# A change to a kernel

A Trainium2 kernel in raw Bass. Each change is traced through the code before it is run; then its result is given, and at the end why.

## The kernel

This version passes the check below. Parts that the changes do not touch are left out, as marked.

~~~python
from contextlib import ExitStack
import concourse.bass as bass
from concourse import mybir
F32 = mybir.dt.float32
BF16 = mybir.dt.bfloat16
U32 = mybir.dt.uint32
I32 = mybir.dt.int32
ALU = mybir.AluOpType
ACT = mybir.ActivationFunctionType
AX = mybir.AxisListType.X
P = 128
B, SEQ, D = 8, 256, 256
TILES = B * SEQ // P
SPARE = 4
KC = D // P
CTX = 77
H, HD, PAD = 16, 16, 32
# ... lines 18 to 29 left out
PACKS = {
# ... lines 31 to 45 left out
ROWS = {
# ... lines 47 to 72 left out
    at, out = 0, {}
# ... lines 74 to 79 left out
class SignalPool:
# ... lines 81 to 89 left out
    def lanes(self, name, n):
        sems = self.sems.setdefault(name, [])
        while len(sems) < n:
            sems.append(self.ctx.enter_context(self.nc.semaphore(f"{name}_{len(sems)}")))
# ... lines 94 to 96 left out
    def __init__(self, pool, stage, trips, lanes, ahead=(), **per):
        self.stage, self.trips, self.lanes, self.per = stage, trips, lanes, per
        at = {n: pool.called(stage, n) for n in per}
        self.sems = {n: pool.lanes(at[n], lanes) for n in per}
        self.before = [(sem, value) for n in ("done", "zT") if n in pool.sems
                       for sem, value in zip(pool.sems[n], pool.raised[n]) if value]
# ... lines 103 to 106 left out
        self.ends = [pool.raised["done"][lane] for lane in (0, 1)]
    def up(self, name, lane=0):
        return self.sems[name][lane], 1
    def at(self, name, lane, trip, n):
        k = self.per[name]
        assert n <= k, (self.stage, name, n, k)
        return self.sems[name][lane], trip * k + (self.base[name][lane] + n)
class Chain:
    def __init__(self, eng, sig, lane, trip, name="dve_step"):
        self.eng, self.sig, self.lane, self.trip, self.name, self.n = eng, sig, lane, trip, name, 0
    def link(self, ins):
        self.n += 1
        ins.then_inc(*self.sig.up(self.name, self.lane))
        self.eng.wait_ge(*self.sig.at(self.name, self.lane, self.trip, self.n))
    def close(self):
        assert self.n == self.sig.per[self.name], (self.sig.stage, self.n)
# ... lines 123 to 126 left out
    def __init__(self, tensor, size, at=0):
        self.tensor, self.size, self.at = tensor, size, at
# ... lines 129 to 157 left out
def w_of(k, stage, name, rows=None):
    at, n = k.pack[stage][name]
    ap = k.slot[stage][:, at:at + n]
    return ap if rows is None else ap.rearrange("p (r n) -> p r n", r=rows)
def row_of(k, stage, name):
    at, n = k.rows[stage][name]
    return k.rowslot[stage][0:1, at:at + n]
def spread_of(k, stage, name):
    at, n = k.spread[stage][name]
    return k.slot[stage][:, at:at + n]
def col_of(k, name, c=0, parts=P):
    at, _ = k.colpos[name]
    return k.cols[0:parts, at + c:at + c + 1]
def scalar_of(k, name, parts=P):
# ... lines 172 to 174 left out
    at, n = k.maskpos[name]
# ... lines 176 to 200 left out
def norms_plan(k, stage, split=0):
    earlier = STAGES[STAGES.index(stage) - 1]
    fresh = 0 if earlier in k.stats_ready else {"L0_attn": TILES, "L3_attn": 2}.get(stage, 4)
    return Bag(sig=Signals(k.signals, stage, 1, 1, dve_step=2 + (fresh > 0) + RSQRT_STEPS,
                           **({"n_step": 2 + RSQRT_STEPS} if split else {})),
               fresh=fresh, ready=k.stats_ready.get(earlier), split=split)
def stats_vector(k, dve, sig, lane, trip, lanes=2):
# ... lines 208 to 214 left out
    ch = Chain(dve, s.sig, 0, 0)
# ... lines 216 to 230 left out
def norms_part_vector(k, dve, s, part):
    v = k.nc.vector
    first, last = (0, s.split) if part == 0 else (s.split, TILES)
    ch = Chain(dve, s.sig, 0, 0, "n_step" if part else "dve_step")
    sem, value = s.ready
    dve.wait_ge(sem, value - (TILES - last) // 2)
    hold(k, dve, "vector")
    for t in range(first, last):
        ins = v.bn_aggr(k.norm[:, t, :], k.stats[:, 6 * (SPARE + t):6 * (SPARE + t + 1)])
    ch.link(ins)
    var = k.var[:, first:last]
    ch.link(v.tensor_scalar(var, k.norm[:, first:last, 1:2].rearrange("p t o -> p (t o)"), LN_EPS, None, ALU.add))
    rsqrt(k, ch.link, k.rstd[:, first:last], var, k.newton[:, first:last])
    ch.close()
# ... lines 245 to 272 left out
def zT_tensor(k, pe, sig, trip, bufs, at=1):
# ... lines 274 to 276 left out
def zT_scalar(k, act, sig, trip, bufs, at=1):
# ... lines 278 to 287 left out
LO, HI = 0, 4
# ... lines 289 to 303 left out
    return Bag(stage=st, z=[c.take(2, D) for _ in range(zs)], zT=c.take(KC, SEQ), qT=[c.take(KC, SEQ) for _ in (0, 1)],
               kT=[c.take(KC, keys) for _ in (0, 1)], v=[c.take(1 + causal, H, VW) for _ in (0, 1)],
               m=c.take(2, 4, 4), rest=c.take(2, 4, 4), parts=c.take(2, 4, PAD, dt=BF16), mT=c.take(SEQ, dt=BF16),
               prob=(late or c).take(4, 4 * SEQ), prob1=(late or c).take(4, 512 * causal),
               raw=(late or c).take(4, SEQ), rec=(late or c).take(2, H), o=(late or c).take(2, D))
def keys_of(s, u):
    return s.kT[u.at][:, :, 0:2 * (SEQ if u.a.causal else CTX)]
def after(eng, s, u, name, i=1):
    if u is not None:
        eng.wait_ge(*s.sig.at(u.a.p + name, 0, u.n, i))
def group(i):
    return slice(PAD * i, PAD * (i + 1))
def x_at(k, n):
    return k.xs[:, SPARE + 2 * n:SPARE + 2 * n + 2, :]
# ... lines 318 to 368 left out
    done = s.sig.up(u.a.p + "part")
# ... lines 370 to 377 left out
def turn_tops_tensor(k, pe, s, u, b, at=0):
# ... lines 379 to 384 left out
def turn_tops_scalar(k, act, s, u, b, at=0):
# ... lines 386 to 435 left out
        at = j % 2 * SEQ
# ... lines 437 to 450 left out
def pair_back_tensor(k, pe, s, u, b=LO):
    after(pe, s, u, "raw", 2)
    for t in (0, 1):
        for j in range(4):
            ins = k.nc.tensor.transpose(k.ps[:, b + t, j * P:(j + 1) * P], s.raw[:, j, t * P:(t + 1) * P],
                                        k.ident[:, :])
    ins.then_inc(*s.sig.up(u.a.p + "back_ps"))
def mean_vector(k, dve, s, u, b=LO):
    v = k.nc.vector
    back = k.ps[:, b:b + 2, :].rearrange("p t (h e) -> p t h e", e=PAD)
    after(dve, s, u, "back_ps")
    v.reciprocal(s.rec, back[:, :, :, HD]).then_inc(*s.sig.up(u.a.p + "rec"))
    after(dve, s, u, "rec")
    v.tensor_tensor(s.o.rearrange("p t (h e) -> p t h e", e=HD), back[:, :, :, 0:HD],
                    s.rec.unsqueeze(3).broadcast_to([P, 2, H, HD]), ALU.mult).then_inc(*s.sig.up(u.a.p + "o"))
def turn_tensor(k, src, out):
    for c in range(KC):
        for t in (0, 1):
            ins = k.nc.tensor.transpose(out[:, (2 * c + t) * P:(2 * c + t + 1) * P], src[:, t, c * P:(c + 1) * P],
                                        k.ident[:, :])
    return ins
def flat(tile):
    return tile.rearrange("p c t -> p (c t)")
# ... lines 474 to 537 left out
def token_out_tensor(k, s, src, w, b, kc=KC):
    for t in (0, 1):
        ins = proj_token(k, k.ps[:, b, t * D:(t + 1) * D], src, t * P, w, None, kc)
    return ins
def batch_stats_vector(k, dve, s, n):
    dve.wait_ge(*s.sig.at("done", 0, n, 1))
    hold(k, dve, "vector")
    for t in (2 * n, 2 * n + 1):
        ins = k.nc.vector.bn_stats(k.stats[:, 6 * (SPARE + t):6 * (SPARE + t + 1)], k.xs[:, SPARE + t, :])
    ins.then_inc(*s.sig.up("stats"))
# ... lines 548 to 564 left out
    at = lambda i: steps[i] if 0 <= i < len(steps) else None
    return at(p), at(p - 1), at(p - 2), at(p + 1), at(p + 2)
def turned_plan(k, st):
    c, late = Carve(k.arena, k.arena_size, UPPER), Carve(k.arena, k.arena_size)
    s = narrow_buffers(c, st, False, late=late)
    s.oT, s.norms = late.take(KC, SEQ), norms_plan(k, st, READY)
    a = narrow("", False)
    s.steps = [step(a, n, n) for n in range(B)]
    s.sig = Signals(k.signals, st, B, 1, z=1, zT_ps=1, zT=1, oT_ps=1, oT=1, out_ps=1, biased=1, done=1, stats=1,
                    **narrow_signals(a))
# ... lines 575 to 578 left out
        now, last, older, soon, _ = neighbours(s.steps, p)
# ... lines 580 to 605 left out
            turn_tensor(k, s.o, k.ps[:, 2, :]).then_inc(*s.sig.up("oT_ps"))
# ... lines 607 to 624 left out
        now, last, _, soon, _ = neighbours(s.steps, p)
# ... lines 626 to 647 left out
        now, last, _, soon, later = neighbours(s.steps, p)
# ... lines 649 to 672 left out
def round_first_vector(k, link, u, power, near):
    v = k.nc.vector
    link(v.tensor_scalar(power.bitcast(U32), u.bitcast(U32), 0x7F800000, None, ALU.bitwise_and))
    link(v.tensor_scalar(power, power, 2.0 ** -6, 1.5 * 2.0 ** 20, ALU.max, ALU.mult))
    link(v.tensor_tensor(near, u, power, ALU.add))
    link(v.tensor_tensor(near, near, power, ALU.subtract))
def round_last_vector(k, link, power, near, out):
    v = k.nc.vector
    link(v.tensor_tensor(power, near, near, ALU.mult))
    link(v.tensor_scalar(power, power, 448.0 ** 2, BIG, ALU.is_gt, ALU.mult))
    link(v.tensor_scalar(power, power, BIG, 0.0, ALU.mult, ALU.mult))
    return v.tensor_tensor(out, power, near, ALU.add)
# ... lines 685 to 714 left out
def fp8_times(s):
    cross = [u for u in s.steps if not u.a.causal]
    last = len(s.steps)
    quant = {6 + 2 * n: cross[n] for n in range(B - 3)} | {last - 1 + i: cross[B - 3 + i] for i in range(3)}
    early = {5 + 2 * n: cross[n] for n in range(B - 3)}
    late = {last - 2 + i: cross[B - 3 + i] for i in range(3)}
    return quant, early, late
def fp8_kernel_vector(k, s, ch, part):
# ... lines 723 to 729 left out
    else:
        ch.link(v.tensor_tensor(f.scale, scalar_of(k, "s_in"), scalar_of(k, "s_k"), ALU.mult))
        round_last_vector(k, ch.link, f.power, f.near, flat(f.kernel)).then_inc(*s.ready.up("f_kernel"))
        ch.close()
def fp8_turn_tensor(k, pe, s, u, b=3):
    experts(pe, s, u, "z")
    turn_tensor(k, s.f.z, k.ps[:, b, :]).then_inc(*s.sig.up("f_zT_ps"))
def fp8_turn_scalar(k, act, s, u, b=3):
    experts(act, s, u, "zT_ps")
    k.nc.scalar.activation(flat(s.f.zb), k.ps[:, b, :], ACT.Copy).then_inc(*s.sig.up("f_zT"))
def fp8_products_tensor(k, pe, s, u, before, b=2):
    if before is not None:
        after(pe, s, before, "done")
    experts(pe, s, u, "q")
    pe.wait_ge(*s.ready.at("f_kernel", 0, 0, 1))
    for t in (0, 1):
        ins = proj_token(k, k.ps[:, b, t * D:(t + 1) * D], s.f.q, t * P, s.f.kernel)
    ins.then_inc(*s.sig.up("f_out_ps"))
def fp8_over_vector(k, dve, s, u, ch):
    if u.n == 0:
        dve.wait_ge(*s.ready.at("f_kernel", 0, 0, 1))
    experts(dve, s, u, "zT")
    over(k, ch.link, s.f.u, flat(s.f.zb), s.f, 0)
def fp8_done_vector(k, dve, s, u, b=2):
    v, f, x = k.nc.vector, s.f, x_at(k, u.n)
    experts(dve, s, u, "out_ps")
    v.tensor_scalar(flat(f.y), k.ps[:, b, :], f.scale, None, ALU.mult).then_inc(*s.sig.up("f_scaled"))
    experts(dve, s, u, "scaled")
    v.tensor_tensor(f.y, f.y, k.fp8_bias.unsqueeze(1).broadcast_to([P, 2, D]), ALU.add).then_inc(*s.sig.up("f_shifted"))
# ... lines 759 to 764 stand in the diff
    dve.wait_ge(*s.sig.at("biased", 0, u.n, 1))
    k.nc.vector.tensor_tensor(x, x, k.ps[:, b, :].rearrange("p (t d) -> p t d", t=2), ALU.add)\
        .then_inc(*s.sig.up("c_done"))
def turned_two_plan(k):
# ... lines 769 to 772 left out
    s.oT, s.hT, s.norms = c.take(KC, SEQ), hT, norms_plan(k, st)
# ... lines 774 to 777 left out
    s.steps = [step(kind, n, p) for p, (kind, n) in enumerate(order)]
    s.sig = Signals(k.signals, st, B, 1, oT_ps=1, oT=1, hT_ps=1, hT=1, c_oT_ps=1, c_oT=1, out_ps=1, biased=1, c_done=1,
                    done=1, stats=1, **narrow_signals(a), **narrow_signals(b), **fp8_signals())
    s.ready = Signals(k.signals, st, 1, 1, f_prep=27, f_kernel=1)
    k.stats_ready["L1_ffn"] = s.sig.at("stats", 0, B - 1, 1)
    return s
def L1_xattn_tensor(k, pe, s):
    enter(k, pe, s.sig)
    first = s.steps[0]
    quant, _, _ = fp8_times(s)
# ... lines 788 to 791 left out
    ends, one = len(s.steps) - 1, s.ahead
    for p in range(ends + 1):
        now, last, older, soon, _ = neighbours(s.steps, p)
# ... lines 795 to 798 left out
        if p == ends:
            pe.wait_ge(*one.sig.at("qk", 0, 0, 1))
        if p in quant:
            fp8_turn_tensor(k, pe, s, quant[p])
# ... lines 803 to 805 left out
            pair_scores_tensor(k, pe, s, now, last, 1)
        if older and older.a.causal:
# ... lines 808 to 814 stand in the diff
        elif soon:
# ... lines 816 to 818 left out
        if last:
            pair_back_tensor(k, pe, s, last)
        if now:
            if soon and soon.a.causal:
                after(pe, s, soon, "zT")
            if p in quant:
# ... lines 825 to 832 left out
        elif soon:
            if last:
                after(pe, s, last, "o")
                after(pe, s, soon, "kv")
                turn_tensor(k, s.o, k.ps[:, 2, :]).then_inc(*s.sig.up(last.a.p + "oT_ps"))
            pe.wait_ge(*s.sig.at("hT", 0, soon.n, 1))
            query_tensor(k, s, soon, s.hT[soon.n % 2], 3)
        if now:
# ... lines 841 to 846 stand in the diff
            turn_tensor(k, s.o, k.ps[:, 2, :]).then_inc(*s.sig.up(last.a.p + "oT_ps"))
        if now and not now.a.causal:
            pair_outputs_tensor(k, pe, s, now, last, 0)
        if p == ends - 1:
            after(pe, s, soon, "q")
            step_z_tensor(k, pe, one, 0, 3)
# ... lines 853 to 858 left out
        elif last:
            token_out_tensor(k, s, s.oT, w_of(k, s.stage, "wo2", KC), 2).then_inc(*s.sig.up("out_ps"))
        if now and now.a.causal:
            turned_scores_tensor(k, pe, s, now, 2)
        if p == ends - 1:
            pe.wait_ge(*k.loaded["L2_attn"])
            step_qk_tensor(k, pe, one, 0, 3)
        if p == ends:
            pe.wait_ge(*one.sig.at("qk", 0, 1, 1))
            step_v_tensor(k, pe, one, 0, 3)
            pair_outputs_tensor(k, pe, s, now, last, 1)
        if p in quant:
# ... lines 871 to 876 stand in the diff
    query_scalar(k, act, s, s.steps[0], 3)
    quant, _, _ = fp8_times(s)
    ends, one = len(s.steps) - 1, s.ahead
    for p in range(ends + 1):
# ... lines 881 to 886 stand in the diff
            turned_z_scalar(k, act, s, soon, 3)
# ... lines 888 to 890 left out
        if p == ends:
            step_z_scalar(k, act, one, 1, 3)
# ... lines 893 to 896 left out
        if p == ends:
# ... lines 898 to 903 stand in the diff
            pair_raw_scalar(k, act, s, now, 0)
        if p == ends - 1:
            step_z_scalar(k, act, one, 0, 3)
            step_qk_scalar(k, act, one, 0, 3)
# ... lines 908 to 913 stand in the diff
                ins = k.nc.scalar.activation(s.hT[last.n % 2][:, c, :], k.ps[:, 2, c * SEQ:(c + 1) * SEQ],
# ... lines 915 to 920 left out
def L1_xattn_vector(k, dve, s):
    enter(k, dve, s.sig)
    constants_vector(k, s)
    norms_vector(k, dve, s.norms)
# ... lines 925 to 929 left out
    quant, early, late = fp8_times(s)
    prep = Chain(dve, s.ready, 0, 0, "f_prep")
# ... lines 932 to 943 stand in the diff
            pair_tops_vector(k, dve, s, now, 1)
        if soon and not soon.a.causal:
            context_kv_vector(k, dve, s, soon, 2)
        if now and now.a.causal:
            if soon.a.causal:
                own_k_vector(k, dve, s, soon, 2)
# ... lines 950 to 955 stand in the diff
        if last:
            mean_vector(k, dve, s, last)
# ... lines 958 to 961 left out
        if p in early:
            for i in range(10):
                expert_norm_vector(k, dve, s, early[p], i)
        if p == ends:
            for i in range(5):
# ... lines 967 to 979 stand in the diff
            expert_z_vector(k, dve, s, early[p])
        if 2 <= p <= 4:
            fp8_kernel_vector(k, s, prep, p - 2)
        if p in quant:
            round_last_vector(k, ch.link, s.f.power, s.f.near, flat(s.f.q)).then_inc(*s.sig.up("f_q"))
# ... lines 985 to 997 stand in the diff
            for t in (0, 1):
                step_z_vector(k, dve, one, 0, t)
            k.nc.vector.tensor_scalar(one.seen, mask_of(k, "keyC")[:, 0:P], 0.0, BIG, ALU.is_ge, ALU.mult)\
                .then_inc(*one.ready.up("seen"))
def L1_xattn_gpsimd(k, pool, s):
# ... lines 1003 to 1008 stand in the diff
    c = Carve(k.arena, k.arena_size)
    s = Bag(stage="L0_xattn", norms=norms_plan(k, "L0_xattn"), z=[c.take(2, D) for _ in (0, 1)], zT=c.take(KC, SEQ),
            qT=[c.take(KC, SEQ) for _ in (0, 1)], kT=[c.take(KC, 2 * CTX) for _ in (0, 1)],
            v=[c.take(1, H, VW) for _ in (0, 1)], left=[c.take(4, 4 * CTX) for _ in (0, 1)],
            top=c.take(2, 16, 8), later=c.take(16, 8), rest=c.take(2, 4, 4), drop=[c.take(4, 4 * CTX, dt=BF16) for _ in (0, 1)],
            parts=c.take(2, 4, PAD, dt=BF16), mT=c.take(SEQ, dt=BF16), prob=c.take(4, 4 * SEQ), raw=c.take(4, SEQ),
# ... lines 1015 to 1022 left out
    s.steps = [step(a, n, n) for n in range(B)]
# ... lines 1024 to 1028 left out
    s.sig = Signals(k.signals, "L0_xattn", B, 1, done=1, stats=1, **{"x_" + name: i for name, i in x.items()},
                    **{"f_" + name: i for name, i in f.items()})
    k.stats_ready["L0_ffn"] = s.sig.at("stats", 0, B - 1, 1)
    return s
def experts(eng, s, u, name, i=1):
    eng.wait_ge(*s.sig.at("f_" + name, 0, u.n, i))
# ... lines 1035 to 1041 left out
def left_scalar(k, act, s, u, t):
    after(act, s, u, "s_ps", t + 1)
    k.nc.scalar.activation(s.left[t], k.ps[:, HI:HI + 4, 0:4 * CTX], ACT.Copy).then_inc(*s.sig.up("x_left"))
def drop_scalar(k, act, s, u, t):
    after(act, s, u, "cut", 8 * (t + 1))
    k.nc.scalar.activation(s.drop[t], s.left[t], ACT.Relu, bias=s.big).then_inc(*s.sig.up("x_drop"))
# ... lines 1048 to 1055 left out
    done = s.sig.up("x_part")
# ... lines 1057 to 1074 left out
        j, at = 2 * r + ab, ab * SEQ
# ... lines 1076 to 1086 left out
def context_kv_scalar(k, act, s, u, b, first):
    after(act, s, u, "kv_ps")
    if first:
        src = cut(k.ps[:, b, 0:2 * P], chunk=KC)
        for c in range(KC):
            for ab in (0, 1):
                ins = k.nc.scalar.activation(s.kT[u.at][:, c, ab * CTX:(ab + 1) * CTX], src[:, c, 0:CTX], ACT.Identity,
                                             scale=col_of(k, "halves", ab), bias=s.kb[:, c, ab:ab + 1])
# ... lines 1095 to 1107 left out
        at = 2 * u.n + t
# ... lines 1109 to 1165 left out
        now, last, older, soon, _ = neighbours(s.steps, n)
# ... lines 1167 to 1223 left out
def expert_gated_scalar(k, act, s, u, j):
# ... lines 1225 to 1229 left out
    else:
        for e in (0, 1):
            ins = k.nc.scalar.activation(f.h3[i][:, e * EH:(e + 1) * EH], h[:, e * EH:(e + 1) * EH], ACT.Copy,
                                         scale=f.gate[:, t, 2 * g + e:2 * g + e + 1])
# ... lines 1234 to 1250 left out
        now, last, _, soon, _ = neighbours(s.steps, n)
# ... lines 1252 to 1293 left out
def expert_norm_vector(k, dve, s, u, i):
    v, f, t, y, n = k.nc.vector, s.f, s.f.t, s.f.rstd, s.f.var
    done = s.sig.up("f_norm")
# ... lines 1297 to 1316 left out
def expert_z_vector(k, dve, s, u):
    experts(dve, s, u, "norm", 13)
    hold(k, dve, "vector")
    for t in (0, 1):
        ins = k.nc.vector.tensor_scalar(s.f.z[:, t, :], k.xs[:, SPARE + 2 * u.n + t, :], s.f.mv[:, t, 0:1],
                                        s.f.rstd[:, t:t + 1], ALU.subtract, ALU.mult)
    ins.then_inc(*s.sig.up("f_z"))
# ... lines 1324 to 1326 left out
    link = s.sig.up("f_step")
# ... lines 1328 to 1378 left out
    _, last, older, _, _ = neighbours(s.steps, n)
# ... lines 1380 to 1391 left out
    if last and at in GATES_AT:
# ... lines 1393 to 1399 left out
    at, _ = k.colpos["L0_xattn_bk"]
# ... lines 1401 to 1434 left out
    for at in range(256):
# ... lines 1436 to 1452 left out
        now, last, _, soon, later = neighbours(s.steps, n)
# ... lines 1454 to 1465 left out
            k.nc.gpsimd.tensor_tensor(x, x, s.f.out, ALU.add).then_inc(*s.sig.up("done"))
# ... lines 1467 to 1490 left out
    s.x1T, s.f, s.st, s.norms = c.take(KC, SEQ), c.take(FF // P, SEQ), [c.take(22), c.take(22)], norms_plan(k, st)
    a = narrow("", True)
    s.steps = [step(a, n, n) for n in range(B)]
    s.sig = Signals(k.signals, st, B, 1, inner=15, x1=1, x1b=1, x1T_ps=1, x1T=1, f_ps=2, f=2, out_ps=1, sum=1,
                    outer=14, biased=1, done=1, stats=1, **narrow_signals(a))
# ... lines 1496 to 1500 left out
    ch = Chain(dve, s.sig, 0, u.n, "inner")
# ... lines 1502 to 1513 left out
    ch = Chain(dve, s.sig, 0, u.n, "outer")
# ... lines 1515 to 1544 left out
        now, last, older, soon, _ = neighbours(s.steps, p)
# ... lines 1546 to 1591 left out
        now, last, older, soon, _ = neighbours(s.steps, p)
# ... lines 1593 to 1622 left out
        now, last, older, soon, later = neighbours(s.steps, p)
# ... lines 1624 to 1653 left out
PARTS = 3
# ... lines 1655 to 1657 left out
def width_one_plan(k):
# ... lines 1659 to 1661 left out
    s = Bag(stage=st, z=c.take(2, D), zT=[c.take(KC, SEQ) for _ in two], parts=c.take(PARTS, 3, SEQ, dt=BF16),
# ... lines 1663 to 1665 left out
            blank=[u.take(8 * SEQ) for u in (c, low)], raw=low.take(SEQ), o=low.take(2, NH1), rec=mid.take(2, NH1),
# ... lines 1667 to 1670 left out
    s.sig = Signals(k.signals, st, B, 1, z=1, zT_ps=1, zT=1, qk_ps=1, qk=1, v_ps=1, v=1, put=2, parts=PARTS, s_ps=GROUPS,
                    prob=GROUPS, first=GROUPS, second=GROUPS, pv=GROUPS, raw=1, back_ps=1, rec=1, o=1, oT_ps=1, oT=1,
                    out_ps=1, done=1, stats=1, split=5)
    s.ready = Signals(k.signals, st, 1, 1, ones=1, seen=1, zeros=1, values=1, blank=1)
# ... lines 1675 to 1679 left out
def window_bank(n):
    return 6 + (n + 1) % 2
# ... lines 1682 to 1720 left out
def group_prob_scalar(k, act, s, n, g):
    at = n * GROUPS + g
# ... lines 1723 to 1726 left out
    k.nc.scalar.activation(s.prob[at % PROBS], k.ps[:, base:base + 3, :].rearrange("p b f -> p (b f)"), ACT.Exp,
                           scale=NH1 ** -0.5).then_inc(*s.sig.up("prob"))
# ... lines 1729 to 1740 left out
def group_values_tensor(k, pe, s, n, g):
# ... lines 1742 to 1744 left out
    if g == 0 and n + 1 < B:
        pe.wait_ge(*s.sig.at("qk", 0, n + 1, 1))
# ... lines 1747 to 1757 left out
def step_z_tensor(k, pe, s, n, b):
    pe.wait_ge(*s.sig.at("z", 0, n, 1))
    if n >= 2:
        pe.wait_ge(*s.sig.at("v", 0, n - 1, 1))
    turn_tensor(k, s.z, k.ps[:, b, :]).then_inc(*s.sig.up("zT_ps"))
def step_qk_tensor(k, pe, s, n, b):
    pe.wait_ge(*s.sig.at("zT", 0, n, 1))
    for i in (0, 1):
        ins = proj_feature(k, k.ps[0:NH1, b, i * SEQ:(i + 1) * SEQ], w_of(k, s.stage, "wqkv", KC), s.zT[n % 2],
                           i * NH1, NH1)
    ins.then_inc(*s.sig.up("qk_ps"))
def step_v_tensor(k, pe, s, n, b):
    pe.wait_ge(*s.sig.at("zT", 0, n, 1))
    for t in (0, 1):
        ins = proj_token(k, k.ps[:, b, t * NH1:(t + 1) * NH1], s.zT[n % 2], t * P,
                         w_of(k, s.stage, "wqkv", KC)[:, :, 2 * NH1:3 * NH1])
    ins.then_inc(*s.sig.up("v_ps"))
def sums_back_tensor(k, pe, s, n, b):
    pe.wait_ge(*s.sig.at("raw", 0, n, 1))
    for t in (0, 1):
        ins = k.nc.tensor.transpose(k.ps[:, b, t * P:(t + 1) * P], s.raw[:, t * P:(t + 1) * P], k.ident[:, :])
    ins.then_inc(*s.sig.up("back_ps"))
def means_turn_tensor(k, pe, s, n, b):
# ... lines 1781 to 1783 left out
    ins.then_inc(*s.sig.up("oT_ps"))
def means_out_tensor(k, pe, s, n, b):
    pe.wait_ge(*s.sig.at("oT", 0, n, 1))
    for t in (0, 1):
# ... lines 1788 to 1795 stand in the diff
            if n == 0 and g == 0:
                pe.wait_ge(*s.sig.at("v", 0, 0, 1))
            if n == 0 and g == 1:
                after(pe, x, left, "raw", 2)
                pe.wait_ge(*x.sig.at("f_scaled", 0, B - 3, 1))
            if n < B:
# ... lines 1802 to 1844 stand in the diff
                    pe.wait_ge(*s.sig.at("qk", 0, soon, 1))
# ... lines 1846 to 1856 left out
def step_z_scalar(k, act, s, n, b):
    act.wait_ge(*s.sig.at("zT_ps", 0, n, 1))
# ... lines 1859 to 1872 stand in the diff
            if n < B:
                group_prob_scalar(k, act, s, n, g)
# ... lines 1875 to 1887 stand in the diff
            if g == 13 and n:
                act.wait_ge(*s.sig.at("oT_ps", 0, last, 1))
                k.nc.scalar.activation(s.oT[0:NH1], k.ps[0:NH1, tail_bank(n), 0:SEQ], ACT.Copy)\
                    .then_inc(*s.sig.up("oT"))
    query_scalar(k, act, s.ahead, s.ahead.steps[0], 3)
def step_z_vector(k, dve, s, n, t):
    if n and t == 0:
        dve.wait_ge(*s.sig.at("zT_ps", 0, n - 1, 1))
    hold(k, dve, "vector")
    at = 2 * n + t
    ins = k.nc.vector.tensor_scalar(s.z[:, t, :], k.xs[:, SPARE + at, :], k.norm[:, at, 0:1], k.rstd[:, at:at + 1],
                                    ALU.subtract, ALU.mult)
    if t:
        ins.then_inc(*s.sig.up("z"))
def step_qk_vector(k, dve, s, n, b):
    v = k.nc.vector
    dve.wait_ge(*s.sig.at("qk_ps", 0, n, 1))
    if n:
        dve.wait_ge(*s.sig.at("parts", 0, n - 1, PARTS))
    v.tensor_copy(s.qkm[0:NH1, 0:2, :], cut(k.ps[0:NH1, b, :], c=2)).then_inc(*s.sig.up("qk"))
def step_bound_vector(k, dve, s, n, i):
    v, done = k.nc.vector, s.sig.up("split")
    q, key, out = (s.qkm[0:NH1, j, :] for j in range(3))
    kmax, kmin = s.kmax[0:NH1], s.kmin[0:NH1]
    if i == 0:
        dve.wait_ge(*s.sig.at("qk", 0, n, 1))
        v.tensor_tensor_scan(kmax, key, key, -BIG, ALU.max, ALU.max)
    elif i == 1:
        v.tensor_tensor_scan(kmin, key, key, BIG, ALU.min, ALU.min).then_inc(*done)
    elif i == 2:
        dve.wait_ge(*s.sig.at("split", 0, n, 1))
        v.scalar_tensor_tensor(kmax, q, -1.0, kmax, ALU.mult, ALU.mult)
    elif i == 3:
        v.scalar_tensor_tensor(kmin, q, -1.0, kmin, ALU.mult, ALU.mult).then_inc(*done)
    else:
        dve.wait_ge(*s.sig.at("split", 0, n, 2))
        v.tensor_tensor(out, kmax, kmin, ALU.min).then_inc(*done)
def step_split_vector(k, dve, s, n, i):
    v, done, part = k.nc.vector, s.sig.up("split"), s.sig.up("parts")
    x, rest, parts = s.qkm[0:NH1], s.rest[0:NH1], s.parts[0:NH1]
    if i == 0:
# ... lines 1929 to 1931 left out
        v.tensor_copy(parts[:, 0], x).then_inc(*part)
    elif i == 1:
        dve.wait_ge(*s.sig.at("parts", 0, n, 1))
        v.tensor_tensor(rest, x, parts[:, 0], ALU.subtract).then_inc(*done)
    elif i == 2:
        dve.wait_ge(*s.sig.at("split", 0, n, 4))
        v.tensor_copy(parts[:, 1], rest).then_inc(*part)
    elif i == 3:
        dve.wait_ge(*s.sig.at("parts", 0, n, 2))
        v.tensor_tensor(rest, rest, parts[:, 1], ALU.subtract).then_inc(*done)
    else:
        dve.wait_ge(*s.sig.at("split", 0, n, 5))
        v.tensor_copy(parts[:, 2], rest).then_inc(*part)
# ... lines 1945 to 1947 left out
    at = v1.rearrange("p t (u g) e -> p t u (g e)", u=4)
# ... lines 1949 to 1958 left out
def means_done_vector(k, dve, s, n, b):
    x = x_at(k, n)
    dve.wait_ge(*s.sig.at("out_ps", 0, n, 1))
# ... lines 1962 to 2037 stand in the diff
            if n == B - 1 and g == 10:
# ... lines 2039 to 2045 left out
            if g == 12 and n:
# ... lines 2047 to 2053 stand in the diff
def one_stats_vector(k, dve, s, n, t):
    dve.wait_ge(*s.sig.at("done", 0, n, 1))
# ... lines 2056 to 2060 left out
def put_vector(k, dve, s, n, half):
    dve.wait_ge(*s.sig.at("v", 0, n, 1))
    if n:
        dve.wait_ge(*s.sig.at("pv", 0, n - 1, 8 * (half + 1)))
    else:
        dve.wait_ge(*s.ready.at("values", 0, 0, 1))
# ... lines 2067 to 2086 stand in the diff
    c = Carve(k.arena, k.arena_size)
    front, back = k.xs[:, 0:SPARE, :], k.xs[:, SPARE + TILES:, :]
    s = Bag(stage="L0_attn", norms=norms_plan(k, "L0_attn"), zT_all=c.take(KC, B * SEQ + MEM),
# ... lines 2090 to 2140 left out
def window_zT_tensor(k, pe, s, u):
# ... lines 2142 to 2144 left out
    turn_tensor(k, s.z[u.n % 2], k.ps[:, 0, :]).then_inc(*u.sig.up("zT_ps"))
# ... lines 2146 to 3646 left out
def build(nc, a):
    ctx = ExitStack()
    with ctx:
# ... lines 3650 to 3692 left out
        sem = lambda name: ctx.enter_context(nc.semaphore(name))
# ... lines 3694 to 3947 left out
~~~

## The check

Each version is built for the chip and then run in the instruction-level simulator with its race detector on. The run must end, and the outputs must be finite and agree with the reference within bounds. A version can fail by a data race, a semaphore race, a deadlock, NaN or inf, wrong values, a read of memory that it has not written, or a refusal by the build. The simulator fills memory that was never written with NaN and refuses most reads of bytes that still belong to an earlier tile. The race detector takes semaphore waits and drains, with what follows from them, as order. Queue order serves between TensorE's matmuls and transposes, except in the row-tile case below; on another engine it does not order a compute instruction's write after an earlier compute instruction's read, whatever the distance. It also counts as data races, when nothing orders them, two engines on one PSUM bank and 32-partition quadrant, reads included; two matmuls from different row tiles of one tiling mode into one bank and quadrant; and two Pool instructions in which different Q7 cores both read or both write the same 16 partitions, the cores being counted from each operand's start partition. A wait on an engine's compute instruction covers its earlier compute instructions. Most reads of SBUF or PSUM bytes last written under another tensor's name are refused, padding included.

## Change 1, to the kernel above

~~~diff
--- before.py
+++ after.py
@@ -759,6 +759,16 @@
     experts(dve, s, u, "shifted")
     v.tensor_tensor(x, x, f.y, ALU.add).then_inc(*s.sig.up("done"))
     batch_stats_vector(k, dve, s, u.n)
+def fp8_scaled_scalar(k, act, s, u, b=2):
+    experts(act, s, u, "out_ps")
+    act.wait_ge(*s.sig.at("done", 0, u.n - 1, 1))
+    k.nc.scalar.activation(flat(s.f.y), k.ps[:, b, :], ACT.Copy, scale=s.f.scale).then_inc(*s.sig.up("f_scaled"))
+def fp8_done_gpsimd(k, pool, s, u):
+    p, y, x = k.nc.gpsimd, s.f.y, x_at(k, u.n)
+    experts(pool, s, u, "scaled")
+    p.tensor_tensor(y, y, k.fp8_bias.unsqueeze(1).broadcast_to([P, 2, D]), ALU.add).then_inc(*s.sig.up("f_shifted"))
+    experts(pool, s, u, "shifted")
+    p.tensor_tensor(x, x, y, ALU.add).then_inc(*s.sig.up("done"))
 def cross_done_vector(k, dve, s, u, b=2):
     x = x_at(k, u.n)
     dve.wait_ge(*s.sig.at("out_ps", 0, u.n, 1))
@@ -808,7 +818,7 @@
             pe.wait_ge(*s.sig.at("hT", 0, older.n, 1))
         elif older:
             after(pe, s, older, "done")
-        if p - 1 in quant:
+        if p - 1 in quant and p < ends:
             experts(pe, s, quant[p - 1], "scaled")
         if soon and soon.a.causal:
             own_k_tensor(k, pe, s, soon, 2)
@@ -841,6 +851,7 @@
             turned_scores_tensor(k, pe, s, now, 1)
         if p == ends:
             step_qk_tensor(k, pe, one, 1, 3)
+            experts(pe, s, quant[p - 1], "scaled")
         if last and (soon is None or soon.a.causal):
             after(pe, s, last, "o")
             after(pe, s, soon, "kv")
@@ -871,6 +882,9 @@
             fp8_products_tensor(k, pe, s, quant[p], last)
         if now and now.a.causal:
             pair_outputs_tensor(k, pe, s, now, last, 0)
+def turned_mean_scalar(k, act, s, u, b):
+    after(act, s, u, "oT_ps")
+    k.nc.scalar.activation(flat(s.oT), k.ps[:, b, :], ACT.Copy).then_inc(*s.sig.up(u.a.p + "oT"))
 def L1_xattn_scalar(k, act, s):
     enter(k, act, s.sig)
     turned_z_scalar(k, act, s, s.steps[0], 3)
@@ -881,6 +895,8 @@
         now, last, _, soon, _ = neighbours(s.steps, p)
         if last:
             pair_raw_scalar(k, act, s, last, 1)
+        if p == ends:
+            fp8_scaled_scalar(k, act, s, quant[p - 1])
         if p in quant:
             fp8_turn_scalar(k, act, s, quant[p])
         if soon and soon.a.causal:
@@ -898,6 +914,8 @@
             act.wait_ge(*one.ready.at("ones", 0, 0, 1))
             for i in range(PARTS):
                 rows_of_part(k, one, act, 0, i, "q")
+            turned_mean_scalar(k, act, s, last, 2)
+            step_qk_scalar(k, act, one, 1, 3)
         if now and now.a.causal and not (last and last.a.causal):
             turned_probs_scalar(k, act, s, now, 2)
         if now and not now.a.causal:
@@ -908,6 +926,7 @@
         if p == ends:
             step_v_scalar(k, act, one, 0, 3)
             pair_raw_scalar(k, act, s, now, 1)
+            fp8_scaled_scalar(k, act, s, quant[p])
         if last and last.a.causal:
             act.wait_ge(*s.sig.at("hT_ps", 0, last.n, 1))
             for c in range(KC):
@@ -932,12 +951,9 @@
     ends, one = len(s.steps) - 1, s.ahead
     for p in range(ends + 1):
         now, last, _, soon, later = neighbours(s.steps, p)
-        if p == ends:
-            for t in (0, 1):
-                step_z_vector(k, dve, one, 1, t)
         if now:
             pair_tops_vector(k, dve, s, now, 0)
-        if p in quant:
+        if p in quant and p < ends:
             ch = Chain(dve, s.sig, 0, quant[p].n, "f_step")
             fp8_over_vector(k, dve, s, quant[p], ch)
         if now:
@@ -950,6 +966,9 @@
             pair_tops_vector(k, dve, s, now, 2)
         if now:
             split_tops_vector(k, dve, s, now)
+        if p == ends:
+            for t in (0, 1):
+                step_z_vector(k, dve, one, 1, t)
         if soon and soon.a.causal:
             if not now.a.causal:
                 own_k_vector(k, dve, s, soon, 2)
@@ -967,13 +986,13 @@
                 step_bound_vector(k, dve, one, 0, i)
             for i in range(5):
                 step_split_vector(k, dve, one, 0, i)
+            ch = Chain(dve, s.sig, 0, quant[p].n, "f_step")
+            fp8_over_vector(k, dve, s, quant[p], ch)
         if p in quant:
             round_first_vector(k, ch.link, s.f.u, s.f.power, s.f.near)
-        if last:
+        if last and p < ends:
             after(dve, s, last, "oT_ps")
             k.nc.vector.tensor_copy(flat(s.oT), k.ps[:, 2, :]).then_inc(*s.sig.up(last.a.p + "oT"))
-        if p == ends:
-            step_qk_vector(k, dve, one, 1, 3)
         if p in early:
             for i in range(10, 13):
                 expert_norm_vector(k, dve, s, early[p], i)
@@ -985,13 +1004,11 @@
             ch.close()
         if last and not last.a.causal:
             cross_done_vector(k, dve, s, last)
-        if p == ends:
-            fp8_done_vector(k, dve, s, quant[p])
-        if p in late:
+        if p in late and p < ends:
             for i in range(13):
                 expert_norm_vector(k, dve, s, late[p], i)
             expert_z_vector(k, dve, s, late[p])
-        if p in quant and p < ends:
+        if p in quant and p < ends - 1:
             fp8_done_vector(k, dve, s, quant[p])
         if p == ends - 2:
             norms_part_vector(k, dve, one.norms, 0)
@@ -1003,6 +1020,8 @@
     enter(k, pool, s.sig)
     for n in range(B):
         bias_gpsimd(k, pool, s, n, "z", "bo2")
+    one_rows_gpsimd(k, s.ahead)
+    fp8_done_gpsimd(k, pool, s, s.steps[-4])
 CHUNKS = 10
 PAIRS_E = E_ALL // 2
 def selected_plan(k):
@@ -1788,8 +1807,44 @@
         ins = products(k, k.ps[:, b, t * D:(t + 1) * D],
                        [(s.oT[0:NH1, t * P:(t + 1) * P], w_of(k, s.stage, "wout")[0:NH1, :])])
     ins.then_inc(*s.sig.up("out_ps"))
+def opening_tensor(k, pe, s, x, n, g):
+    older, left = x.steps[-2], x.steps[-1]
+    if n == 0:
+        if g == 0:
+            pair_back_tensor(k, pe, x, left, 6)
+        if g == 2:
+            after(pe, x, left, "o")
+            turn_tensor(k, x.o, k.ps[:, 7, :]).then_inc(*x.sig.up("c_oT_ps"))
+        if g == 4:
+            after(pe, x, left, "oT")
+            token_out_tensor(k, x, x.oT, w_of(k, x.stage, "wo2", KC), 7).then_inc(*x.sig.up("out_ps"))
+        if g == 6:
+            after(pe, x, left, "done")
+            fp8_turn_tensor(k, pe, x, older, 7)
+        if g == 8:
+            experts(pe, x, older, "zT")
+            step_v_tensor(k, pe, s, 1, 7)
+        if g == 11:
+            step_z_tensor(k, pe, s, 2, 7)
+        if g == 13:
+            step_qk_tensor(k, pe, s, 2, 7)
+        if g == 15:
+            pe.wait_ge(*s.sig.at("qk", 0, 2, 1))
+            fp8_turn_tensor(k, pe, x, left, 7)
+    else:
+        if g == 6:
+            pe.wait_ge(*s.sig.at("zT", 0, 3, 1))
+            fp8_products_tensor(k, pe, x, older, None, 6)
+        if g == 8:
+            experts(pe, x, older, "scaled")
+            step_qk_tensor(k, pe, s, 3, 6)
+        if g == 14:
+            pe.wait_ge(*s.sig.at("oT", 0, 0, 1))
+            fp8_products_tensor(k, pe, x, left, None, 6)
+        if g == 15:
+            experts(pe, x, left, "scaled")
 def L2_attn_tensor(k, pe, s):
-    x, older, left = s.behind, s.behind.steps[-2], s.behind.steps[-1]
+    x, left = s.behind, s.behind.steps[-1]
     for n in range(B + 1):
         b, last, soon = window_bank(n), n - 1, n + 2
         for g in range(GROUPS):
@@ -1802,43 +1857,20 @@
                 group_scores_tensor(k, pe, s, n, g)
             at = n * GROUPS + g - LAG
             if at == GROUPS:
-                experts(pe, x, older, "scaled")
+                experts(pe, x, left, "zT")
             if 0 <= at < B * GROUPS:
                 group_values_tensor(k, pe, s, at // GROUPS, at % GROUPS)
             if n == B and g == LAG:
                 pe.wait_ge(*k.loaded["L2_xattn"])
                 context_kv_tensor(k, pe, s.ahead, s.ahead.steps[0], 2)
-            if n == 0 and g == 0:
-                pair_back_tensor(k, pe, x, left, 6)
-            if n == 0 and g == 2:
-                after(pe, x, left, "o")
-                fp8_turn_tensor(k, pe, x, older, 7)
-            if n == 0 and g == 3:
-                experts(pe, x, older, "zT")
-                turn_tensor(k, x.o, k.ps[:, 7, :]).then_inc(*x.sig.up("c_oT_ps"))
-            if n == 0 and g == 6:
-                after(pe, x, left, "oT")
-                token_out_tensor(k, x, x.oT, w_of(k, x.stage, "wo2", KC), 7).then_inc(*x.sig.up("out_ps"))
-            if n == 0 and g == 8:
-                after(pe, x, left, "done")
-            if n == 0 and g == 14:
-                pe.wait_ge(*s.sig.at("qk", 0, soon, 1))
-                fp8_turn_tensor(k, pe, x, left, 7)
-            if n == 1 and g == 0:
-                experts(pe, x, left, "zT")
-                fp8_products_tensor(k, pe, x, older, None, 7)
-            if n == 1 and g == 14:
-                pe.wait_ge(*s.sig.at("oT", 0, last, 1))
-                fp8_products_tensor(k, pe, x, left, None, 6)
-            if n == 1 and g == 15:
-                experts(pe, x, left, "scaled")
-            if g == (4 if n else 8) and n + 1 < B:
-                if n:
-                    pe.wait_ge(*s.sig.at("raw", 0, last, 1))
+            if n < 2:
+                opening_tensor(k, pe, s, x, n, g)
+            if n >= 1 and g == 4 and n + 1 < B:
+                pe.wait_ge(*s.sig.at("raw", 0, last, 1))
                 step_v_tensor(k, pe, s, n + 1, b)
-            if g == (5 if n else 9) and soon < B:
+            if n >= 1 and g == 5 and soon < B:
                 step_z_tensor(k, pe, s, soon, b)
-            if g == (7 if n else 11) and soon < B:
+            if n >= 2 and g == 7 and soon < B:
                 step_qk_tensor(k, pe, s, soon, b)
             if g == 10 and n:
                 if soon < B:
@@ -1859,14 +1891,38 @@
     k.nc.scalar.activation(flat(s.zT[n % 2]), k.ps[:, b, :], ACT.Copy).then_inc(*s.sig.up("zT"))
 def step_qk_scalar(k, act, s, n, b):
     act.wait_ge(*s.sig.at("qk_ps", 0, n, 1))
+    if n:
+        act.wait_ge(*s.sig.at("parts", 0, n - 1, PARTS))
     k.nc.scalar.activation(s.qkm[0:NH1, 0:2, :], cut(k.ps[0:NH1, b, :], c=2), ACT.Copy).then_inc(*s.sig.up("qk"))
 def step_v_scalar(k, act, s, n, b):
     act.wait_ge(*s.sig.at("v_ps", 0, n, 1))
     if n >= 2:
         act.wait_ge(*s.sig.at("put", 0, n - 2, 2))
     k.nc.scalar.activation(s.v[n % 2], cut(k.ps[:, b, 0:2 * NH1], t=2), ACT.Copy).then_inc(*s.sig.up("v"))
+def opening_scalar(k, act, s, x, n, g):
+    older, left = x.steps[-2], x.steps[-1]
+    if n == 0:
+        if g == 3:
+            turned_mean_scalar(k, act, x, left, 7)
+        if g == 6:
+            fp8_turn_scalar(k, act, x, older, 7)
+        if g == 8:
+            step_v_scalar(k, act, s, 1, 7)
+        if g == 11:
+            step_z_scalar(k, act, s, 2, 7)
+        if g == 13:
+            step_qk_scalar(k, act, s, 2, 7)
+        if g == 15:
+            fp8_turn_scalar(k, act, x, left, 7)
+    else:
+        if g == 6:
+            fp8_scaled_scalar(k, act, x, older, 6)
+        if g == 8:
+            step_qk_scalar(k, act, s, 3, 6)
+        if g == 14:
+            fp8_scaled_scalar(k, act, x, left, 6)
 def L2_attn_scalar(k, act, s):
-    x, older, left = s.behind, s.behind.steps[-2], s.behind.steps[-1]
+    x = s.behind
     for n in range(B + 1):
         b, last, soon = window_bank(n), n - 1, n + 2
         for g in range(GROUPS):
@@ -1875,13 +1931,11 @@
             if g == 3 and n:
                 act.wait_ge(*s.sig.at("pv", 0, last, GROUPS))
                 k.nc.scalar.activation(s.raw, k.ps[:, b, 0:SEQ], ACT.Copy).then_inc(*s.sig.up("raw"))
-            if n == 0 and g == 2:
-                fp8_turn_scalar(k, act, x, older, 7)
-            if n == 0 and g == 14:
-                fp8_turn_scalar(k, act, x, left, 7)
-            if g == (4 if n else 8) and n + 1 < B:
+            if n < 2:
+                opening_scalar(k, act, s, x, n, g)
+            if n >= 1 and g == 4 and n + 1 < B:
                 step_v_scalar(k, act, s, n + 1, b)
-            if g == (5 if n else 9) and soon < B:
+            if n >= 1 and g == 5 and soon < B:
                 step_z_scalar(k, act, s, soon, b)
             if n == B and g == 11:
                 turned_z_scalar(k, act, s.ahead, s.ahead.steps[0], 3)
@@ -1962,76 +2016,122 @@
     k.nc.vector.tensor_tensor(x, x, k.ps[:, b, :].rearrange("p (t d) -> p t d", t=2), ALU.add)\
         .then_inc(*s.sig.up("done"))
 BOUND_AT = (9, 10, 13, 13, 14)
-BOUND_LATE = (13, 13, 14, 14, 14)
+def opening_vector(k, dve, s, x, n, g):
+    older, left, f = x.steps[-2], x.steps[-1], x.f
+    if n == 0:
+        if g == 0:
+            put_vector(k, dve, s, 0, 0)
+            batch_stats_vector(k, dve, x, B - 4)
+        if g == 1:
+            mean_vector(k, dve, x, left, 6)
+        if g == 2:
+            put_vector(k, dve, s, 0, 1)
+            for i in range(0, 4):
+                expert_norm_vector(k, dve, x, older, i)
+        if g == 3:
+            for i in range(4, 10):
+                expert_norm_vector(k, dve, x, older, i)
+        if g == 4:
+            for i in range(10, 13):
+                expert_norm_vector(k, dve, x, older, i)
+            expert_z_vector(k, dve, x, older)
+        if g == 5:
+            for i in (0, 1):
+                step_bound_vector(k, dve, s, 1, i)
+            cross_done_vector(k, dve, x, left, 7)
+        if g == 6:
+            for i in (2, 3, 4):
+                step_bound_vector(k, dve, s, 1, i)
+        if g in (7, 8):
+            for i in (2 * g - 14, 2 * g - 13):
+                step_split_vector(k, dve, s, 1, i)
+        if g == 9:
+            step_split_vector(k, dve, s, 1, 4)
+            for t in (0, 1):
+                step_z_vector(k, dve, s, 2, t)
+        if g == 10:
+            s.over_six = Chain(dve, x.sig, 0, older.n, "f_step")
+            fp8_over_vector(k, dve, x, older, s.over_six)
+        if g == 11:
+            for i in range(0, 4):
+                expert_norm_vector(k, dve, x, left, i)
+        if g == 12:
+            for i in range(4, 10):
+                expert_norm_vector(k, dve, x, left, i)
+        if g == 13:
+            for i in range(10, 13):
+                expert_norm_vector(k, dve, x, left, i)
+            expert_z_vector(k, dve, x, left)
+        if g == 14:
+            round_first_vector(k, s.over_six.link, f.u, f.power, f.near)
+        if g == 15:
+            for t in (0, 1):
+                step_z_vector(k, dve, s, 3, t)
+            batch_stats_vector(k, dve, x, B - 3)
+    else:
+        if g == 0:
+            for i in (0, 1):
+                step_bound_vector(k, dve, s, 2, i)
+        if g == 1:
+            for i in (2, 3, 4):
+                step_bound_vector(k, dve, s, 2, i)
+        if g == 2:
+            round_last_vector(k, s.over_six.link, f.power, f.near, flat(f.q)).then_inc(*x.sig.up("f_q"))
+            s.over_six.close()
+        if g in (3, 4):
+            for i in (2 * g - 6, 2 * g - 5):
+                step_split_vector(k, dve, s, 2, i)
+        if g == 5:
+            step_split_vector(k, dve, s, 2, 4)
+        if g == 6:
+            s.over_seven = Chain(dve, x.sig, 0, left.n, "f_step")
+            fp8_over_vector(k, dve, x, left, s.over_seven)
+        if g == 8:
+            round_first_vector(k, s.over_seven.link, f.u, f.power, f.near)
+        if g == 9:
+            batch_stats_vector(k, dve, x, B - 2)
+            step_bound_vector(k, dve, s, 3, 0)
+        if g == 10:
+            round_last_vector(k, s.over_seven.link, f.power, f.near, flat(f.q)).then_inc(*x.sig.up("f_q"))
+            s.over_seven.close()
+        if g == 11:
+            step_bound_vector(k, dve, s, 3, 1)
+        if g == 13:
+            for i in (2, 3):
+                step_bound_vector(k, dve, s, 3, i)
+        if g == 14:
+            step_bound_vector(k, dve, s, 3, 4)
 def L2_attn_vector(k, dve, s):
-    x, older, left = s.behind, s.behind.steps[-2], s.behind.steps[-1]
-    f = x.f
+    x = s.behind
     dve.wait_ge(*s.ready.at("seen", 0, 0, 1))
     for n in range(B + 1):
         b, last, soon = window_bank(n), n - 1, n + 2
         for g in range(GROUPS):
             if n < B:
                 group_first_vector(k, dve, s, n, g)
-            if n == 0 and g in (0, 2):
-                put_vector(k, dve, s, 0, g // 2)
-            if n == 0 and g == 1:
-                mean_vector(k, dve, x, left, 6)
-            if n == 0 and g in (2, 3):
-                for i in (0, 1) if g == 2 else (2, 3, 4):
-                    step_bound_vector(k, dve, s, 1, i)
-            if n == 0 and g == 3:
+            if n < 2:
+                opening_vector(k, dve, s, x, n, g)
+            if n == 2 and g == 1:
+                batch_stats_vector(k, dve, x, B - 1)
+            if n >= 2 and g == (1 if n == 2 else 0):
+                means_done_vector(k, dve, s, n - 2, window_bank(n - 1))
+            if n == 2 and g == 2:
+                norms_part_vector(k, dve, s.norms, 1)
+            if n == 2 and g == 3:
                 for t in (0, 1):
-                    step_z_vector(k, dve, s, 2, t)
-            if n == 0 and g == 5:
-                after(dve, x, left, "oT_ps")
-                k.nc.vector.tensor_copy(flat(x.oT), k.ps[:, 7, :]).then_inc(*x.sig.up("c_oT"))
-            if n == 0 and g in (4, 5, 6):
-                for i in {4: (0, 1), 5: (2,), 6: (3, 4)}[g]:
-                    step_split_vector(k, dve, s, 1, i)
-            if n == 0 and g == 7:
-                cross_done_vector(k, dve, x, left, 7)
-                over_six = Chain(dve, x.sig, 0, older.n, "f_step")
-                fp8_over_vector(k, dve, x, older, over_six)
-            if n == 0 and g in (8, 9):
-                for i in range(7) if g == 8 else range(7, 13):
-                    expert_norm_vector(k, dve, x, left, i)
-            if n == 0 and g == 9:
-                expert_z_vector(k, dve, x, left)
-            if n == 0 and g == 10:
-                round_first_vector(k, over_six.link, f.u, f.power, f.near)
-            if n == 0 and g == 11:
-                round_last_vector(k, over_six.link, f.power, f.near, flat(f.q)).then_inc(*x.sig.up("f_q"))
-                over_six.close()
-            if n == 1 and g == 1:
-                fp8_done_vector(k, dve, x, older, 7)
-            if n == 1 and g == 6:
-                over_seven = Chain(dve, x.sig, 0, left.n, "f_step")
-                fp8_over_vector(k, dve, x, left, over_seven)
-            if n == 1 and g == 7:
-                round_first_vector(k, over_seven.link, f.u, f.power, f.near)
-            if n == 1 and g == 11:
-                round_last_vector(k, over_seven.link, f.power, f.near, flat(f.q)).then_inc(*x.sig.up("f_q"))
-                over_seven.close()
-            if n == 1 and g == 14:
-                fp8_done_vector(k, dve, x, left, 6)
-            if g == 0 and n >= 2:
-                means_done_vector(k, dve, s, n - 2, window_bank(n - 1))
-            if n == 2 and g == 0:
-                norms_part_vector(k, dve, s.norms, 1)
-            if n == 2 and g in (2, 3):
-                step_z_vector(k, dve, s, 4, g - 2)
-            if 1 <= g < 6 and 1 <= n < B - 1:
-                step_split_vector(k, dve, s, n + 1, g - 1)
+                    step_z_vector(k, dve, s, 4, t)
+            at = g - (4 if n == 2 else 1)
+            if 0 <= at < 5 and 2 <= n < B - 1:
+                step_split_vector(k, dve, s, n + 1, at)
             if g == 5 and 1 <= n < B:
                 put_vector(k, dve, s, n, 1)
             if g in (6, 7) and n >= 2:
                 one_stats_vector(k, dve, s, n - 2, g - 6)
-            if g == (8 if n else 12) and soon < B:
+            if g == 8 and n >= 2 and soon < B:
                 step_qk_vector(k, dve, s, soon, b)
-            bound_at = BOUND_AT if n else BOUND_LATE
-            if g in bound_at and soon < B:
+            if g in BOUND_AT and n >= 2 and soon < B:
                 for i in range(5):
-                    if bound_at[i] == g:
+                    if BOUND_AT[i] == g:
                         step_bound_vector(k, dve, s, soon, i)
             if n == B - 1 and g == 9:
                 norms_part_vector(k, dve, s.ahead.norms, 0)
@@ -2047,7 +2147,7 @@
                 means_vector(k, dve, s, last, tail_bank(n))
             if g == 12 and n + 1 < B:
                 put_vector(k, dve, s, n + 1, 0)
-            if g >= 14 and soon + 1 < B and n != 1:
+            if g >= 14 and soon + 1 < B and n >= 2:
                 step_z_vector(k, dve, s, soon + 1, g - 14)
     means_done_vector(k, dve, s, B - 1, tail_bank(B))
     batch_stats_vector(k, dve, s, B - 1)
@@ -2067,20 +2167,30 @@
     part = slice(8 * half, 8 * half + 8)
     k.nc.vector.tensor_copy(place_of(s.v1, 0)[:, :, :, part], split_heads(s.v[n % 2])[:, :, :, part])\
         .then_inc(*s.sig.up("put"))
-def L2_attn_gpsimd(k, pool, s):
-    p, x = k.nc.gpsimd, s.behind
+def one_rows_gpsimd(k, s):
+    p = k.nc.gpsimd
     p.memset(s.blank[0], 0.0)
     p.memset(s.krows[0], 1.0)
     p.memset(s.krows[1], 1.0).then_inc(*s.ready.up("ones"))
+def L2_attn_gpsimd(k, pool, s):
+    p, x = k.nc.gpsimd, s.behind
+    older, left = x.steps[-2], x.steps[-1]
     after(pool, x, x.steps[-1], "o_ps", 2)
     p.memset(s.v1, 0.0).then_inc(*s.ready.up("zeros"))
     pool.wait_ge(*s.ready.at("zeros", 0, 0, 1))
     p.memset(place_of(s.v1, 1), 1.0).then_inc(*s.ready.up("values"))
-    p.memset(s.blank[1], 0.0).then_inc(*s.ready.up("blank"))
     pool.wait_ge(*s.ready.at("seen", 0, 0, 1))
     for n in range(B):
         for g in range(GROUPS):
             group_second_gpsimd(k, pool, s, n, g)
+            if n == 0 and g == 1:
+                p.memset(s.blank[1], 0.0).then_inc(*s.ready.up("blank"))
+            if n == 0 and g == 3:
+                fp8_done_gpsimd(k, pool, x, x.steps[-3])
+            if n == 1 and g == 7:
+                fp8_done_gpsimd(k, pool, x, older)
+            if n == 1 and g == 15:
+                fp8_done_gpsimd(k, pool, x, left)
 SC = SLOTS // P
 SH_HALF = SLOTS // 2
 def memory_plan(k):
~~~

### Trace

1. Hunks in order.
 - New `fp8_scaled_scalar` (ACT, bank `b`, writes `f.y`) and `fp8_done_gpsimd` (Pool, `f.y` and `x`).
 - L1 PE: the `scaled` wait at `p == ends` moves behind `step_qk_tensor(one,1,3)`.
 - New `turned_mean_scalar`. L1 ACT at `ends` gains two scaled copies, the mean copy and `step_qk_scalar(one,1)`.
 - L1 DVE: `step_z_vector(one,1)` and the last `fp8_over` move later. The `oT` copy, `step_qk_vector`, the last `expert_norm` and two `fp8_done_vector` leave.
 - L1 Pool gains `one_rows_gpsimd` and the done of `steps[-4]`.
 - L2 PE, ACT and DVE: the n = 0 and 1 work is rescheduled in `opening_*` on banks 6 and 7. `step_qk_scalar` gains a `parts` wait.
 - L2 DVE at n = 2: batch stats, `means_done`, norms and splits shift.
 - L2 Pool: `blank[1]` moves to g 1, and three `fp8_done_gpsimd` calls arrive.

2. Which cross step belongs to which p? The calls use `batch_stats_vector(k, dve, x, B - 4)` through `B - 1` beside `steps[-4]` to `[-1]`, so the last four are cross 4 to 7. `fp8_times` gives p 6, 8, 10, 12, 14 to cross 0–4, and `last - 1` = ends = 15 to cross 5. With `p < ends - 1`, DVE finishes cross 0–3 (the last at p 12), and Pool finishes 4–7. Each `done`, `f_scaled` and `f_shifted` is raised once per n.

3. Do increments from two engines race? `f_scaled` for n = 4 on ACT follows `act.wait_ge(*s.sig.at("done", 0, u.n - 1, 1))`, the DVE done of n = 3. Pool follows `scaled`. So DVE's third increments precede ACT's and Pool's fourth. The same wait protects `f.y`: done n-1 is the instruction that reads `y`. In L2, DVE raises its first `done` in `means_done_vector` at n 2, g 1, after `batch_stats_vector(k, dve, x, B - 1)` has waited for Pool's last. That order is closed.

4. Operands. ACT takes a per-partition scale, as the Trainium skill's ScalarE page allows, and reads PSUM into SBUF. Pool touches only `y`, `x` and `fp8_bias`, all SBUF, which respects the rule that GpSimd cannot reach PSUM. `f.scale` is written before `f_kernel`, which PE waits for ahead of `f_out_ps`. `fp8_bias` was read by DVE for n = 3 before Pool's turn, so its writer is ordered through `done`. Pool's two adds have `experts(pool, s, u, "shifted")` between them.

5. Does Pool's write of `x` meet an earlier DVE read? `expert_z_vector` reads `x` before DVE raises `f_q`; PE waits `q`, ACT `out_ps`, Pool `scaled`. The chain covers it, and later statistics wait `done`.

6. The removed DVE waits on `out_ps`: who now keeps `f.q` from being rewritten while PE reads it?
 - Cross 5 at p 15: `mean_vector` waits `back_ps`, raised by PE after the p 14 products.
 - Cross 6 (n 1, g 2): DVE waited done 5 at n 0, g 15.
 - Cross 7 (n 1, g 10): DVE waited done 6 at g 9.
 All three stand in front of `round_last_vector`.

7. p = 15, the circular-wait question. DVE: tops, `split_tops`, z 1 (needs `zT_ps` 0 from p 14), mean, bounds and splits of 0, over, q, `cross_done`. ACT: `pair_raw(last,1)`, scaled 4, turn, z copy, rows, mean copy, qk 1. PE issues `pair_scores_tensor(k, pe, s, now, last, 1)` ahead of `pair_back`; where its `step_z_tensor(one,1)` stands is left out, so whether it precedes scores needed by tops is not visible. The tops' needs before z 1 look to be PE scores. `step_qk_scalar` waits parts 0, which DVE finishes without needing qk 1. The mean copy waits `oT_ps`, whose PE turn waits `o` and scaled 4; ACT issued scaled 4 earlier. `token_out` then feeds `c_done`, products 5 and scaled 5. No visible cycle arises.

8. Bank 2 at p 15. Between the old and new place of the `scaled` wait, the bank-2 writers shown are gated by `soon`, which is None. The turn into bank 2 comes after it. Leaving stage L1, bank 2 is protected by `pe.wait_ge(*x.sig.at("f_scaled", 0, B - 3, 1))` at g 1.

9. `c_oT` passes from DVE to ACT. ACT waits the PE turn for `steps[-2]`; the DVE copy of the previous step fed an earlier PE `token_out`, so `oT` is also free, although that `token_out` wait is in left-out lines.

10. L2 n = 0, bank 7:
 - g 0 back; g 1 mean; g 2 waits `o`, turns; g 3 ACT copies.
 - g 4 waits `oT`, projects; g 5 DVE adds.
 - g 6 waits done, turns six; g 8 waits `zT`, v 1.
 - g 11 z 2 waits v 1; g 13 qk 2 waits zT 2; g 15 waits qk 2, turns seven.
 - At `at == GROUPS` PE waits `experts(pe, x, left, "zT")` before window 1 uses bank 7.
 Each handover between engines has a semaphore, as the PSUM page demands by bank.

11. n = 1, bank 6: g 4 waits raw 0, v 2; g 5 z 3 waits v 2; g 6 waits zT 3, products six; g 8 waits scaled, qk 3; g 10 needs qk 3; g 14 waits oT 0, products seven; g 15 waits scaled. Again no gap.

12. Could those waits close a ring? Six's q is at n 1, g 2; ACT scales at g 6; Pool finishes after its g 7; DVE waits at g 9. PE has issued scores up to g 8 by then and goes on. Seven: q at g 10, `oT` by ACT at g 13, products and scale at g 14, Pool after g 15, DVE at n 2, g 1. Every wait points to an earlier slot.

13. Buffers reused in the opening. `f.z` for seven (g 13) follows `fp8_over` at g 10, which waited `zT` six and so PE's read. `f.zb` for seven is written after `f_z`, later than DVE's read. `s.z` for 3 waits `zT_ps` 2. `qkm` for 2 and 3 waits `parts` 1 (g 9) and 2 (n 1, g 5). qk 4 returns to DVE after split 4 of 3 at n 2, g 8, written earlier in the loop body, so `qk` increments stay ordered.

14. Norms: z 3 uses tiles 6 and 7. The split of these norms is not shown, but part 0 at `ends - 2` can count only stats of cross 0–3, the same as before. Counts of `f_norm`, `f_step` and `split` stay whole.

15. `one_rows_gpsimd` keeps its place in Pool's queue, only before the new done, so ACT's `ones` wait cannot be caught behind `f_scaled`. `blank[1]` is set after group 1; its consumer is left out, and it still raises `blank` under its own semaphore.

16. Weighing: nothing printed fails. The riskiest access is ACT's write of `f.y` while Pool may still read it, closed by the `done` wait for `u.n - 1`. The residual risk lies in unseen positions at p 15 and the `blank` consumer. The forecast is that it should pass.

Verdict before the run: it passes the check (chance of passing: 80 in 100).

### Result

The version deadlocked.

~~~text
DeadlockException: Deadlock detected!
simulate(): machine quiescent with 52 timeline(s) still parked — deadlock:
  core 0 I-1022: parked on SemWait { wait: SyncWait { sync_type: semaphore, id: 164, ant_name: Some("of_stage_40_0"), wait_mode: sem_ge_imm, wait_value: Some(24), wait_reg: None }, receive_overhead_ns: 35 }
  core 0 I-106: parked on SemWait { wait: SyncWait { sync_type: semaphore, id: 194, ant_name: Some("blank_of_L2_attn_0"), wait_mode: sem_ge_imm, wait_value: Some(1), wait_reg: None }, receive_overhead_ns: 0 }
  core 0 I-18793: parked on SemWait { wait: SyncWait { sync_type: semaphore, id: 100, ant_name: Some("done_0"), wait_mode: sem_ge_imm, wait_value: Some(29), wait_reg: None }, receive_overhead_ns: 8 }
[cut]
~~~

## Trying a fix

The cut message shows waits for `done_0` at 29 and `blank_of_L2_attn_0` at 1, both raised by Pool. With a likely base of 24, 29 is `done` of cross 4, the count that ACT's copy of cross 5 and `batch_stats_vector(k, dve, x, B - 4)` await. Step 2 took `s.steps[-4]` for cross 4, but `steps` mixes causal and cross steps. `early` gives cross 4 to p 13, and its norms stand before `cross_done_vector` of `steps[12]`, so `steps[-4]` is likely causal step 7. `fp8_done_gpsimd` then awaits the eighth `f_scaled`, which itself needs cross 4's `done`; Pool never reaches `blank`. Pool needs the step ACT scaled, `quant[ends - 1]`. The cross steps at `steps[-3]` to `[-1]` stay.

~~~diff
--- before.py
+++ after.py
@@ -1022,5 +1022,5 @@
         bias_gpsimd(k, pool, s, n, "z", "bo2")
     one_rows_gpsimd(k, s.ahead)
-    fp8_done_gpsimd(k, pool, s, s.steps[-4])
+    fp8_done_gpsimd(k, pool, s, fp8_times(s)[0][len(s.steps) - 2])
 CHUNKS = 10
 PAIRS_E = E_ALL // 2
~~~

Pool now awaits the fifth `f_scaled`, which ACT raises at p 15 after `done` of cross 3, and raises `done` of cross 4 on the right rows of `x`. ACT's copy of cross 5 and the statistics can follow, and Pool goes on to `blank`. No count changes. The remaining risk is a fault that the early stop hid: the later place of `blank[1]`, whose consumer is left out, or a race in the rescheduled opening. A pass is more likely than not. Chance of passing: 70 in 100.

The patched version passed the check.

The run confirms that the wrong step in Pool's L1 call was the deadlock, and no other fault showed; the patched version was not run on a chip. That `steps[-4]` is causal step 7 still rests on the left-out `order`. The patch cures the fault: Pool gets the step ACT scales as `quant[p - 1]`, with no wait added and no overlap given up. The unedited hunks were tested only together.

## Why change 1 failed

The code decides this: `experts` waits on `u.n`, and `x_at` also goes by `n`, so a producer and its consumer must name the same `n`. Before the change DVE finished cross 0 to 5 in L1 through `quant[p]`, from the same table as PE's products there. Only in L2 did list positions enter, as `steps[-2]` and `steps[-1]` for cross 6 and 7.

A chip would likely hang too (not run); the Trainium skill's page on debugging hangs lists unsatisfiable semaphore waits as a cause.

The trace in hindsight. Step 2 went wrong: "the last four are cross 4 to 7". It inferred that from `B - 4` appearing beside `steps[-4]`, treating a batch number as a list position. Only the last three steps are used as cross 5, 6 and 7. Its "Pool finishes 4–7" and "raised once per n" fall with it, because Pool's call in L1 did not name n = 4.

`order` is left out, but `fp8_times` with the order of calls in the DVE loop body was enough to doubt that entry. Putting a causal step's n into `experts(pool, s, u, "scaled")` would have shown the wait.

Step 12's "Every wait points to an earlier slot" therefore holds only for the L2 waits it lists. It took Pool as having left L1, where Pool's wait points to a later slot in L2. Step 7's search for a cycle did not include Pool, so its "No visible cycle arises" does not hold: scaled 5 waits for `done` of n = 4, which stands behind Pool's wait.

Step 3 also miscounts: DVE handles cross 0 to 3, so its fourth increments precede the fifth, not the third the fourth. The order it gives for Pool's first done is sound once the call names n = 4, as in the patched version.

To carry over. When work moves to another engine and picks its step by its position in a list of mixed kinds, work out that entry's kind and `n` from the schedule, then check who raises the semaphore value it waits for and whether that depends on the waiting engine.
